# # Moving the beta addition from GpSimd to VectorE, and reordering the VectorE prologue and first-block loop

A Trainium2 kernel in raw Bass, reviewed for correctness before it was run.

## The reference

~~~python
import numpy as np
import jax
import jax.numpy as jnp
def _softmax(x, axis=-1):
    return jax.nn.softmax(x, axis=axis)
def _gelu(x):
    return jax.nn.gelu(x, approximate=True)
def _silu(x):
    return jax.nn.silu(x)
def _sigmoid(x):
    return jax.nn.sigmoid(x)
def _layernorm(x, axis=-1, eps=1e-05):
    m = jnp.mean(x, axis=axis, keepdims=True)
    v = jnp.var(x, axis=axis, keepdims=True)
    return (x - m) / jnp.sqrt(v + eps)
def _scatter_add(tgt, idx, src, axis=0):
    return tgt.at[idx].add(src)
def _segment_sum(src, seg, n):
    return jax.ops.segment_sum(src, seg, n)
kernel_name = 'mk_adj_preln_d2_adj_r2_517814'
def setup_inputs(seed: int=0):
    np.random.seed(seed)
    _w = jnp.asarray
    def _rec_inputs():
        import jax
        import jax.numpy as jnp
        _gk = jax.random.key(seed)
        x = 0.0001732 + 1 * jax.random.normal(jax.random.fold_in(_gk, 1), (5120, 64), jnp.float32)
        _a = jax.random.bernoulli(jax.random.fold_in(_gk, 2), 0.0015625, (5120, 5120))
        _af = _a.astype(jnp.float32)
        _af = _af * jax.random.uniform(jax.random.fold_in(_gk, 3), (5120, 5120), jnp.float32, 0.05, 0.02)
        adj = _af
        return (x, adj)
    x, adj = _rec_inputs()
    def _L0_gnn_setup():
        import jax, jax.numpy as jnp
        import numpy as np
        N_USERS = 2048
        N_ITEMS = 3072
        EMB = 64
        LN_EPS = 1e-05
        key = jax.random.key(seed)
        ks = jax.random.split(key, 10)
        N = N_USERS + N_ITEMS
        ego = jax.random.normal(ks[0], (N, EMB), jnp.float32)
        adj = (jax.random.uniform(ks[1], (N, N), jnp.float32) < 0.01).astype(jnp.float32) * 0.02
        xav = float(np.sqrt(6.0 / (EMB + EMB)))
        W_u = jax.random.uniform(ks[2], (EMB, EMB), jnp.float32, -xav, xav)
        W_i = jax.random.uniform(ks[3], (EMB, EMB), jnp.float32, -xav, xav)
        diag_u = jax.random.uniform(ks[4], (N_USERS,), jnp.float32, 0.99, 1.01)
        diag_i = jax.random.uniform(ks[5], (N_ITEMS,), jnp.float32, 0.99, 1.01)
        par_u = jax.random.uniform(ks[6], (2,), jnp.float32, 0.0, 0.99)
        par_i = jax.random.uniform(ks[7], (2,), jnp.float32, 0.0, 0.99)
        ln_gamma = jnp.ones((EMB,), jnp.float32)
        ln_beta = jnp.zeros((EMB,), jnp.float32)
        return {'ego_embeddings': ego, 'adj': adj, 'W_u': W_u, 'diag_u': diag_u, 'par_u': par_u, 'W_i': W_i, 'diag_i': diag_i, 'par_i': par_i, 'ln_gamma': ln_gamma, 'ln_beta': ln_beta}
    _L0_gnn_all = _L0_gnn_setup()
    _L0_gnn_in = {k: v for k, v in _L0_gnn_all.items() if k in ('W_u', 'diag_u', 'par_u', 'W_i', 'diag_i', 'par_i', 'ln_gamma', 'ln_beta')}
    del _L0_gnn_all
    def _L1_gnn_setup():
        import jax, jax.numpy as jnp
        import numpy as np
        N = 8192
        F = 64
        O = 64
        key = jax.random.key(seed)
        k1, k2, k3 = jax.random.split(key, 3)
        features = jax.random.normal(k1, (N, F), dtype=jnp.float32)
        adj = jax.random.uniform(k2, (N, N), dtype=jnp.float32)
        W = jax.random.normal(k3, (O, 2 * F), dtype=jnp.float32)
        return {'features': features, 'adj': adj, 'W': W}
    _L1_gnn_all = _L1_gnn_setup()
    _L1_gnn_in = {k: v for k, v in _L1_gnn_all.items() if k in ('W',)}
    del _L1_gnn_all
    return {'x': x, 'adj': adj, 'L0_gnn_W_u': _L0_gnn_in['W_u'], 'L0_gnn_diag_u': _L0_gnn_in['diag_u'], 'L0_gnn_par_u': _L0_gnn_in['par_u'], 'L0_gnn_W_i': _L0_gnn_in['W_i'], 'L0_gnn_diag_i': _L0_gnn_in['diag_i'], 'L0_gnn_par_i': _L0_gnn_in['par_i'], 'L0_gnn_ln_gamma': _L0_gnn_in['ln_gamma'], 'L0_gnn_ln_beta': _L0_gnn_in['ln_beta'], 'L1_gnn_W': _L1_gnn_in['W']}
def reference(x, adj, L0_gnn_W_u, L0_gnn_diag_u, L0_gnn_par_u, L0_gnn_W_i, L0_gnn_diag_i, L0_gnn_par_i, L0_gnn_ln_gamma, L0_gnn_ln_beta, L1_gnn_W):
    import jax
    import jax.numpy as jnp
    def _L0_gnn_ref(ego_embeddings, adj, W_u, diag_u, par_u, W_i, diag_i, par_i, ln_gamma, ln_beta):
        import jax, jax.numpy as jnp
        import numpy as np
        N_USERS = 2048
        N_ITEMS = 3072
        EMB = 64
        LN_EPS = 1e-05
        nu = diag_u.shape[0]
        res = ego_embeddings
        ego_u = ego_embeddings[:nu]
        ego_i = ego_embeddings[nu:]
        u = par_u[0] * par_u[1] * (diag_u[:, None] * ego_u @ W_u) + ego_u
        i = par_i[0] * par_i[1] * (diag_i[:, None] * ego_i @ W_i) + ego_i
        e = jnp.concatenate([u, i], axis=0)
        h = adj @ (adj.T @ e)
        mu = jnp.mean(h, axis=-1, keepdims=True)
        var = jnp.var(h, axis=-1, keepdims=True)
        out = (h - mu) * jax.lax.rsqrt(var + LN_EPS) * ln_gamma + ln_beta + res
        return out
    def _L1_gnn_ref(features, adj, W):
        import jax, jax.numpy as jnp
        import numpy as np
        N = 8192
        F = 64
        O = 64
        deg = jnp.sum(adj, axis=1, keepdims=True)
        neigh = adj @ features / (deg + 1.0)
        data = jnp.concatenate([features, neigh], axis=-1)
        return data @ W.T
    h = jnp.maximum(_layernorm(x, axis=-1), 0.0)
    x = x + _L0_gnn_ref(h, adj, L0_gnn_W_u, L0_gnn_diag_u, L0_gnn_par_u, L0_gnn_W_i, L0_gnn_diag_i, L0_gnn_par_i, L0_gnn_ln_gamma, L0_gnn_ln_beta)
    h = jnp.maximum(_layernorm(x, axis=-1), 0.0)
    x = x + _L1_gnn_ref(h, adj, L1_gnn_W)
    return x
_drawn_inputs = setup_inputs
def setup_inputs(seed=0):
    import zlib
    import numpy as np
    out = dict(_drawn_inputs(seed))
    spreads = {'L0_gnn_ln_gamma': (1.0, 0.2), 'L0_gnn_ln_beta': (0.0, 0.1)}
    factors = {}
    for name, (base, spread) in spreads.items():
        noise = np.random.default_rng([zlib.crc32(name.encode()), seed]).standard_normal(out[name].shape)
        drawn = base * np.exp(spread * noise) if base else spread * noise
        out[name] = jnp.asarray(drawn.astype(out[name].dtype))
    for name, factor in factors.items():
        out[name] = (out[name] * factor).astype(out[name].dtype)
    return out
~~~

## The kernel before

This version passed the check below.

~~~python
from contextlib import ExitStack
import concourse.bass as bass
from concourse import mybir
F32 = mybir.dt.float32
F32R = mybir.dt.float32r
BF16 = mybir.dt.bfloat16
ALU = mybir.AluOpType
ACT = mybir.ActivationFunctionType
AX = mybir.AxisListType
P = 128
N = 5120
D = 64
EPS = 1e-5
NT = N // P
BANK = 512
W = 256
CB = W // P
NB = N // W
Y = BANK // P
NU = NT // Y
SLOTS = 10
G = BANK // D
NG = NT // G
UT = 2048 // P
WUI = 0
WBD = WUI + 4 * D
DIAG = WBD + 4 * D
PAR = DIAG + NT
GAM = PAR + 4
BET = GAM + D
SMALL = BET + D
IN_PSUM = [0, 2, 4, 6]
IN_SBUF = [g for g in range(NU) if g not in IN_PSUM]
NS = len(IN_SBUF)
RES = NB - 1
BU = NB - 1
assert NU % SLOTS == 0 and NB % SLOTS == 0 and NU % 2 == 0 and BU % 2 == 1
def build(nc, x, units, units_T, small, out):
    with ExitStack() as ctx:
        def sb(name, shape, dt=F32):
            return ctx.enter_context(nc.sbuf_tensor(name, shape, dt))
        def sem(name):
            return ctx.enter_context(nc.semaphore(name))
        kept = sb("kept", [P, 2, CB, N], F32R)
        nat = sb("nat", [P, SLOTS, Y * W])
        ring = sb("ring", [P, 4, 2, BANK], F32R)
        eg = sb("eg", [P, NT, 2, D], F32R)
        hT = sb("hT", [P, N])
        xr = sb("xr", [P, NT, D])
        tT = sb("tT", [P, W])
        th = sb("th", [P, CB, 2, D], F32R)
        yT = sb("yT", [P, BANK])
        ident = sb("ident", [P, P])
        twoid = sb("twoid", [P, D])
        zeros = sb("zeros", [P, BANK], BF16)
        degp = sb("degp", [P, NT, NB])
        rdeg = sb("rdeg", [P, 3, NT])
        coef = sb("coef", [P, NT])
        parp = sb("parp", [P, 2])
        sm = sb("sm", [P, SMALL])
        eps = sb("eps", [P, 1])
        first = sb("first", [P, 1])
        fb = sb("fb", [P, 2, G, D])
        fT = sb("fT", [P, G // 2, P])
        st = sb("st", [P, 4, G, 6])
        mv = sb("mv", [P, 4, G, 2])
        sd = sb("sd", [P, 4, G])
        rs = sb("rs", [P, 4, G])
        nm = sb("nm", [P, 2, G])
        wui = sm[:, WUI:WBD].rearrange("p (w h d) -> p w h d", w=2, h=2)
        wbd = sm[:, WBD:DIAG].rearrange("p (h m) -> p h m", h=2)
        par = sm[:, PAR:GAM].rearrange("p (w n) -> p w n", w=2)
        gam, bet = sm[:, GAM:BET], sm[:, BET:SMALL]
        h0 = hT[:, 0:NT * D].rearrange("p (k d) -> p k d", d=D)
        hn = hT[:].rearrange("p (c q) -> p c q", c=NG)[:, :, 0:G * D]
        hn = hn.rearrange("p c (y d) -> p c y d", d=D)
        ps = ctx.enter_context(nc.psum_tensor("ps", [P, 8 * BANK], F32))
        ACC, TB, TR = 4, 5, 6
        YG, HB, FB = 2, 5, 7
        BACC, BFIN = 0, 6
        def bank(b, n=BANK):
            return ps[:, b * BANK:b * BANK + n]
        def tiles(b, n=G):
            return bank(b, n * D).rearrange("p (y d) -> p y d", d=D)
        yg = ps[:, YG * BANK:(YG + 2) * BANK].rearrange("p (y m d) -> p y m d", m=2, d=D)
        x_landed = [sem(f"x_landed{g}") for g in range(NG)]
        small_landed = sem("small_landed")
        landed = [sem(f"landed{s}") for s in range(SLOTS)]
        stored = sem("stored")
        consts = sem("consts")
        vec = sem("vec")
        pool_own = sem("pool_own")
        h0_var = sem("h0_var")
        h0_sd = sem("h0_sd")
        h0_ready = sem("h0_ready")
        h0_T = sem("h0_T")
        h0T_ready = sem("h0T_ready")
        hw_done = sem("hw_done")
        ef_ready = sem("ef_ready")
        eh_ready = sem("eh_ready")
        e_ready = sem("e_ready")
        xh_ready = sem("xh_ready")
        xrb_ready = sem("xrb_ready")
        nat_h = sem("nat_h")
        nat_l = sem("nat_l")
        t_summed = sem("t_summed")
        t_copied = sem("t_copied")
        t_turned = sem("t_turned")
        t_high = sem("t_high")
        t_ready = sem("t_ready")
        h_summed = sem("h_summed")
        h_added = sem("h_added")
        h_copied = sem("h_copied")
        piece_T = sem("piece_T")
        piece_h = [sem(f"piece_h{c}") for c in range(CB)]
        piece_l = sem("piece_l")
        h_turned = sem("h_turned")
        hn_var = sem("hn_var")
        hn_sd = sem("hn_sd")
        h_centred = sem("h_centred")
        x2_ready = sem("x2_ready")
        x2_var = sem("x2_var")
        x2_sd = sem("x2_sd")
        x2_rs = sem("x2_rs")
        f_ready = sem("f_ready")
        f_T = sem("f_T")
        fT_ready = sem("fT_ready")
        y_done = sem("y_done")
        gh_ready = sem("gh_ready")
        g_ready = sem("g_ready")
        b_h = sem("b_h")
        b_l = [sem(f"b_l{c}") for c in range(CB)]
        b_used = sem("b_used")
        y_summed = sem("y_summed")
        y_copied = sem("y_copied")
        y_turned = sem("y_turned")
        y_scaled = sem("y_scaled")
        final = sem("final")
        block = ctx.enter_context(nc.Block())
        def landed_a(i, g):
            return (i * (NU // SLOTS) + g // SLOTS + 1) * 16
        def landed_b(r, u):
            per = NB // SLOTS - (u % SLOTS == SLOTS - 1)
            return (NB * NU // SLOTS + r * per + u // SLOTS + 1) * 16
        def rows_of(dram, n):
            return dram[n * P:(n + 1) * P, :] if isinstance(n, int) else dram[bass.ds(n * P, P), :]
        def parts(u, c):
            return ring[:, u % 2 * CB + c]
        def b_units(s):
            us = [u for u in range((s - 2) * 4, (s - 1) * 4) if 0 <= u < BU]
            return [us[n:n + 1] for n in range(4)]
        def h_units(s):
            return range(Y + 4 * s, min(Y + 4 * s + 4, NU))
        def row_groups(engine, steps):
            with engine.Fori(0, (NU - 2) // 2) as m:
                steps(2 * m + 1, 1)
                steps(2 * m + 2, 0)
            steps(NU - 1, 1)
        @block.sync
        def _(sp):
            def load_x(g):
                sp.dma_start(xr[:, g * G:(g + 1) * G, :], x[:, g * G:(g + 1) * G, :]).then_inc(x_landed[g], 16)
            def load_a(i, g):
                if not (isinstance(i, int) and i == 0 and g < SLOTS):
                    sp.wait_ge(piece_T, (i * NU + g - SLOTS + 1) * CB)
                sp.dma_start(nat[:, g % SLOTS], rows_of(units, i * NU + g)).then_inc(landed[g % SLOTS], 16)
            def load_b(r, u):
                if isinstance(r, int) and r == 0 and u < SLOTS:
                    sp.wait_ge(piece_T, (NB * NU + u - SLOTS + 1) * CB)
                else:
                    back = SLOTS if u >= SLOTS else BU if u == SLOTS - 1 else BU - SLOTS
                    for c in range(CB):
                        sp.wait_ge(b_l[c], r * BU + u - back + 1)
                sp.dma_start(nat[:, u % SLOTS], rows_of(units_T, r * BU + u)).then_inc(landed[u % SLOTS], 16)
            load_x(0)
            sp.dma_start(sm[:], small).then_inc(small_landed, 16)
            load_a(0, 0)
            load_x(1)
            load_a(0, 1)
            load_x(2)
            load_a(0, 2)
            load_x(3)
            load_a(0, 3)
            load_x(4)
            for g in range(4, NU):
                load_a(0, g)
            with sp.Fori(1, NB) as i:
                for g in range(NU):
                    load_a(i, g)
            for u in range(BU):
                load_b(0, u)
            with sp.Fori(1, NU) as r:
                for u in range(BU):
                    load_b(r, u)
        @block.gpsimd
        def _(pool):
            nc.gpsimd.memset(ident[:], 0.0).then_inc(pool_own, 1)
            nc.gpsimd.memset(twoid[:], 0.0).then_inc(pool_own, 1)
            nc.gpsimd.memset(zeros[:], 0.0).then_inc(consts, 1)
            nc.gpsimd.memset(eps[:], EPS).then_inc(consts, 1)
            pool.wait_ge(pool_own, 2)
            nc.gpsimd.affine_select(out=ident[:], in_=ident[:], compare_op=ALU.not_equal, fill=1.0, base=0,
                                    pattern=[[-1, P]], channel_multiplier=1).then_inc(consts, 1)
            nc.gpsimd.affine_select(out=twoid[:], in_=twoid[:], compare_op=ALU.not_equal, fill=1.0, base=0,
                                    pattern=[[-1, D]], channel_multiplier=1).then_inc(pool_own, 1)
            pool.wait_ge(pool_own, 3)
            nc.gpsimd.affine_select(out=twoid[:], in_=twoid[:], compare_op=ALU.not_equal, fill=1.0, base=-D,
                                    pattern=[[-1, D]], channel_multiplier=1).then_inc(consts, 1)
            own = 3
            def low(i, g):
                for p in range(2):
                    pool.wait_ge(nat_h, (i * NU + g) * 2 + p + 1)
                    a = (2 * g + p) % 4
                    nc.gpsimd.tensor_tensor(ring[:, a, 1, :],
                                            nat[:, g % SLOTS, p * BANK:(p + 1) * BANK],
                                            ring[:, a, 0, :].bitcast(F32),
                                            ALU.subtract).then_inc(nat_l, 1)
            pool.wait_ge(small_landed, 16)
            low(0, 0)
            low(0, 1)
            for g in range(NG):
                ks = slice(g * G, g * G + G)
                for n in (2 * g + 2, 2 * g + 3):
                    low(n // NU, n % NU)
                pool.wait_ge(xh_ready, g + 1)
                nc.gpsimd.tensor_tensor(xr[:, ks, :], xr[:, ks, :], bet.unsqueeze(1).to_broadcast([P, G, D]),
                                        ALU.add).then_inc(xrb_ready, 1)
            for g in range(2, NU):
                low(1, g)
            with pool.Fori(2, NB) as i:
                for g in range(NU):
                    low(i, g)
            pool.wait_ge(xrb_ready, NG)
            def b_low(u):
                pool.wait_ge(b_h, u * CB + 2)
                nc.gpsimd.tensor_tensor(parts(u, 1)[:, 1, :], nat[:, u % SLOTS, BANK:2 * BANK],
                                        parts(u, 1)[:, 0, :].bitcast(F32), ALU.subtract).then_inc(b_l[1], 1)
            for s in range(NG + 2):
                first, *others = b_units(s)
                for u in first:
                    b_low(u)
                if s < NG:
                    ks = slice(s * G, s * G + G)
                    pool.wait_ge(h_centred, s + 1)
                    nc.gpsimd.tensor_tensor(hn[:, s], hn[:, s], rs[:, s % 2, :].unsqueeze(2).to_broadcast([P, G, D]),
                                            ALU.mult).then_inc(pool_own, 1)
                    pool.wait_ge(pool_own, own + 1)
                    nc.gpsimd.tensor_tensor(hn[:, s], hn[:, s], gam.unsqueeze(1).to_broadcast([P, G, D]),
                                            ALU.mult).then_inc(pool_own, 1)
                    own += 2
                    pool.wait_ge(pool_own, own)
                    nc.gpsimd.tensor_tensor(xr[:, ks, :], xr[:, ks, :], hn[:, s], ALU.add).then_inc(x2_ready, 1)
                for us in others:
                    for u in us:
                        b_low(u)
        @block.tensor
        def _(pe):
            pe.wait_ge(consts, 4)
            pe.wait_ge(small_landed, 16)
            def h0_turn(g):
                pe.wait_ge(h0_ready, g + 1)
                if g >= 1:
                    pe.wait_ge(h0T_ready, g)
                for y in range(G // 2):
                    mm = nc.tensor.transpose(bank(2)[:, y * P:(y + 1) * P], h0[:, g * G + 2 * y:g * G + 2 * y + 2, :],
                                             ident[:])
                mm.then_inc(h0_T, 1)
            def h0_w(g):
                pe.wait_ge(h0T_ready, g + 1)
                if g >= 1:
                    pe.wait_ge(ef_ready, g)
                who = 0 if g * G < UT else 1
                for y in range(G):
                    mm = nc.tensor.matmul(bank(3)[:, y * D:(y + 1) * D], fT[:, y // 2, :], wui[:, who, y % 2, :],
                                          start=True, stop=True)
                mm.then_inc(hw_done, 1)
            def sum_t(i, g):
                n = i * NU + g
                if g == 0 and not (isinstance(i, int) and i == 0):
                    pe.wait_ge(t_copied, i)
                for y in range(Y):
                    if y % 2 == 0:
                        pe.wait_ge(nat_l, n * 2 + y // 2 + 1)
                    a = (2 * g + y // 2) % 4
                    for s in range(2):
                        mm = nc.tensor.matmul(bank(TB, W), eg[:, g * Y + y, :, :], ring[:, a, s, (y % 2) * W:(y % 2 + 1) * W],
                                              start=(g == 0 and y == 0 and s == 0),
                                              stop=(g == NU - 1 and y == Y - 1 and s == 1), skip_group_check=True)
                mm.then_inc(t_summed, 1)
            def turn_t(i):
                pe.wait_ge(t_copied, i + 1)
                if not (isinstance(i, int) and i == 0):
                    pe.wait_ge(h_added, i * NS)
                for c in range(CB):
                    mm = nc.tensor.matmul(bank(ACC)[:, c * D:(c + 1) * D], tT[:, c * P:(c + 1) * P], twoid[:],
                                          start=True, stop=True)
                mm.then_inc(t_turned, 1)
            def sum_h(i, g):
                n = i * NU + g
                pe.wait_ge(piece_l, (n + 1) * CB)
                if g == 0:
                    pe.wait_ge(t_ready, i + 1)
                if g in IN_PSUM:
                    to = bank(IN_PSUM.index(g))
                else:
                    to = bank(ACC)
                    if IN_SBUF.index(g) > 0:
                        pe.wait_ge(h_added, i * NS + IN_SBUF.index(g))
                for c in range(CB):
                    for s in range(2):
                        mm = nc.tensor.matmul(to, th[:, c, :, :], kept[:, s, c, g * BANK:(g + 1) * BANK],
                                              start=(g in IN_SBUF and c == 0 and s == 0),
                                              stop=(g in IN_SBUF and c == CB - 1 and s == 1), skip_group_check=True)
                mm.then_inc(h_summed, 1)
            def turn_unit(i, g):
                n = i * NU + g
                for c in range(CB):
                    if not (isinstance(i, int) and n == 0):
                        pe.wait_ge(piece_l, (n - 1) * CB + c + 1)
                    for y in range(Y):
                        mm = nc.tensor.transpose(bank(TR + c)[:, y * P:(y + 1) * P],
                                                 nat[:, g % SLOTS, y * W + c * P:y * W + (c + 1) * P], ident[:])
                    mm.then_inc(piece_T, 1)
            def block_steps(i):
                for g in range(NU):
                    sum_t(i, g)
                    sum_h(i - 1, g)
                    turn_unit(i, g)
                turn_t(i)
            for g in range(2):
                h0_turn(g)
                h0_w(g)
            for k in range(NG):
                pe.wait_ge(e_ready, k + 1)
                sum_t(0, 2 * k)
                if k + 2 < NG:
                    h0_turn(k + 2)
                turn_unit(0, 2 * k)
                if k + 2 < NG:
                    h0_w(k + 2)
                sum_t(0, 2 * k + 1)
                turn_unit(0, 2 * k + 1)
            turn_t(0)
            pe.wait_ge(ef_ready, NG)
            for b in range(len(IN_PSUM)):
                nc.tensor.matmul(bank(b), zeros[:, 0:P], zeros[:], start=True, stop=False, skip_group_check=True)
            with pe.Fori(1, NB) as i:
                block_steps(i)
            def turn_h(c):
                units = range((c + 1) * G // Y)
                pe.wait_ge(h_copied, len([g for g in units if g in IN_PSUM]))
                pe.wait_ge(h_added, (NB - 1) * NS + len([g for g in units if g in IN_SBUF]))
                if c >= 2:
                    pe.wait_ge(h_centred, c - 1)
                elif c == 1:
                    pe.wait_ge(piece_l, NB * NU * CB)
                for y in range(G):
                    k = c * G + y
                    mm = nc.tensor.matmul(bank(HB + c % 2)[:, y * D:(y + 1) * D], hT[:, k * P:(k + 1) * P], twoid[:],
                                          start=True, stop=True)
                mm.then_inc(h_turned, 1)
            def f_turn(c):
                pe.wait_ge(f_ready, c + 1)
                if c >= 1:
                    pe.wait_ge(fT_ready, c)
                for y in range(G // 2):
                    mm = nc.tensor.transpose(bank(FB)[:, y * P:(y + 1) * P], fb[:, c % 2, 2 * y:2 * y + 2, :], ident[:])
                mm.then_inc(f_T, 1)
            def f_w(c):
                pe.wait_ge(fT_ready, c + 1)
                if c >= 1:
                    pe.wait_ge(g_ready, c)
                else:
                    pe.wait_ge(h_copied, len(IN_PSUM))
                for y in range(G):
                    mm = nc.tensor.matmul(ps[:, YG * BANK + y * P:YG * BANK + (y + 1) * P], fT[:, y // 2, :],
                                          wbd[:, y % 2, :], start=True, stop=True)
                mm.then_inc(y_done, 1)
            def b_sum(r, u, odd=0):
                for c in range(CB):
                    pe.wait_ge(b_l[c], r * BU + u + 1)
                    for s in range(2):
                        mm = nc.tensor.matmul(bank(BACC + odd), eg[:, u * CB + c, :, :], parts(u + odd, c)[:, s, :],
                                              start=(u == 0 and c == 0 and s == 0), stop=False,
                                              skip_group_check=True)
                    mm.then_inc(b_used, 1)
            def b_kept(r, odd=0):
                for c in range(CB):
                    for s in range(2):
                        rows = slice(r * BANK, (r + 1) * BANK) if isinstance(r, int) else bass.ds(r * BANK, BANK)
                        mm = nc.tensor.matmul(bank(BACC + odd), eg[:, RES * CB + c, :, :], kept[:, s, c, rows],
                                              start=False, stop=(c == CB - 1 and s == 1), skip_group_check=True)
                mm.then_inc(y_summed, 1)
            def b_finish(r):
                pe.wait_ge(y_copied, r + 1)
                if not (isinstance(r, int) and r == 0):
                    pe.wait_ge(y_scaled, r)
                for y in range(Y):
                    mm = nc.tensor.matmul(bank(BFIN)[:, y * D:(y + 1) * D], yT[:, y * P:(y + 1) * P], twoid[:],
                                          start=True, stop=True)
                mm.then_inc(y_turned, 1)
            for g in range(Y):
                sum_h(NB - 1, g)
            turn_h(0)
            turn_h(1)
            for s in range(NG + 2):
                b = b_units(s)
                if b[0]:
                    pe.wait_ge(g_ready, s - 1)
                for u in b[0]:
                    b_sum(0, u)
                for g in h_units(s):
                    sum_h(NB - 1, g)
                if 0 <= s - 1 < NG:
                    f_turn(s - 1)
                if s + 2 < NG:
                    turn_h(s + 2)
                if 0 <= s - 1 < NG:
                    f_w(s - 1)
                for u in b[1] + b[2] + b[3]:
                    b_sum(0, u)
            b_kept(0)
            def group_steps(r, odd):
                for u in range(BU):
                    b_sum(r, u, odd)
                    if u == 3:
                        b_finish(r - 1)
                b_kept(r, odd)
            row_groups(pe, group_steps)
            b_finish(NU - 1)
        @block.scalar
        def _(act):
            act.wait_ge(consts, 4)
            def h0_std(g):
                act.wait_ge(h0_var, g + 1)
                nc.scalar.activation(sd[:, g % 2, :], mv[:, g % 2, :, 1], ACT.Sqrt, bias=eps[:]).then_inc(h0_sd, 1)
            def h0T_copy(g):
                act.wait_ge(h0_T, g + 1)
                if g >= 1:
                    act.wait_ge(hw_done, g)
                nc.scalar.copy(fT[:], bank(2).rearrange("p (y r) -> p y r", r=P)).then_inc(h0T_ready, 1)
            def e_high(g):
                act.wait_ge(ef_ready, g + 1)
                nc.scalar.copy(eg[:, g * G:(g + 1) * G, 0, :], fb[:, g % 2, :, :]).then_inc(eh_ready, 1)
            def high(i, g):
                act.wait_ge(landed[g % SLOTS], landed_a(i, g))
                if not (isinstance(i, int) and i == 0 and g < 2):
                    act.wait_ge(t_summed, i * NU + g - 1)
                for y in range(Y):
                    a = (2 * g + y // 2) % 4
                    ins = nc.scalar.activation(ring[:, a, 0, (y % 2) * W:(y % 2 + 1) * W], nat[:, g % SLOTS, y * W:(y + 1) * W],
                                               ACT.Copy, accum_out=degp[:, g * Y + y, bass.ds(i, 1)])
                    if y % 2 == 1:
                        ins.then_inc(nat_h, 1)
            def keep_high(i, g):
                for c in range(0 if isinstance(i, int) and i == 0 else 1, CB):
                    act.wait_ge(piece_T, (i * NU + g) * CB + c + 1)
                    nc.scalar.copy(kept[:, 0, c, g * BANK:(g + 1) * BANK], bank(TR + c)).then_inc(piece_h[c], 1)
            def copy_t(i):
                act.wait_ge(t_summed, (i + 1) * NU)
                if not (isinstance(i, int) and i == 0):
                    act.wait_ge(t_turned, i)
                nc.scalar.copy(tT[:], bank(TB, W)).then_inc(t_copied, 1)
            def t_split(i):
                act.wait_ge(t_turned, i + 1)
                nc.scalar.copy(th[:, :, 0, :], tiles(ACC, CB)).then_inc(t_high, 1)
            def block_steps(i, more=True):
                for g in range(NU):
                    if g < NU - 2:
                        high(i, g + 2)
                    elif more:
                        high(i + 1, g + 2 - NU)
                    if g == NU - 1:
                        copy_t(i)
                    keep_high(i, g)
                t_split(i)
            nc.scalar.activation(first[:], eps[:], ACT.Sqrt)
            h0_std(0)
            h0_std(1)
            h0T_copy(0)
            high(0, 0)
            h0_std(2)
            high(0, 1)
            h0T_copy(1)
            e_high(0)
            h0_std(3)
            e_high(1)
            for k in range(NG):
                if k + 2 < NG:
                    h0T_copy(k + 2)
                for g in (2 * k, 2 * k + 1):
                    high(*((0, g + 2) if g < NU - 2 else (1, g + 2 - NU)))
                    if g == NU - 1:
                        copy_t(0)
                    keep_high(0, g)
                    if g % 2 == 0 and k + 4 < NG:
                        h0_std(k + 4)
                    if g % 2 == 1 and k + 2 < NG:
                        e_high(k + 2)
            t_split(0)
            with act.Fori(1, NB - 1) as i:
                block_steps(i)
            block_steps(NB - 1, more=False)
            def copy_h(g):
                act.wait_ge(h_summed, (NB - 1) * NU + g + 1)
                nc.scalar.copy(hT[:, g * BANK:(g + 1) * BANK], bank(IN_PSUM.index(g))).then_inc(h_copied, 1)
            def std(c, which, have, give):
                act.wait_ge(have, c + 1)
                nc.scalar.activation(sd[:, which, :], mv[:, which, :, 1], ACT.Sqrt, bias=eps[:]).then_inc(give, 1)
            def b_high(r, u, odd=0):
                act.wait_ge(landed[u % SLOTS], landed_b(r, u))
                if isinstance(r, int) and r == 0 and u < 2:
                    act.wait_ge(t_summed, NB * NU)
                for c in range(CB):
                    if not (isinstance(r, int) and r == 0 and u < 2):
                        act.wait_ge(b_used, (r * BU + u - 2) * CB + c + 1)
                    nc.scalar.copy(parts(u + odd, c)[:, 0, :], nat[:, u % SLOTS, c * BANK:(c + 1) * BANK]
                                   ).then_inc(b_h, 1)
            def make_f(c):
                act.wait_ge(x2_rs, c + 1)
                if c >= 2:
                    act.wait_ge(f_T, c - 1)
                for y in range(G):
                    a = nc.scalar.activation(fb[:, c % 2, y, :], xr[:, c * G + y, :], ACT.Relu,
                                             bias=nm[:, c % 2, y:y + 1], scale=rs[:, 2 + c % 2, y:y + 1])
                a.then_inc(f_ready, 1)
            for g in range(Y):
                if g in IN_PSUM:
                    copy_h(g)
            std(0, 0, hn_var, hn_sd)
            for s in range(NG + 2):
                b = b_units(s)
                for u in b[0]:
                    b_high(0, u)
                if 0 <= s - 1 < NG:
                    make_f(s - 1)
                for g in h_units(s):
                    if g in IN_PSUM:
                        copy_h(g)
                for u in b[1]:
                    b_high(0, u)
                if s + 1 < NG:
                    std(s + 1, (s + 1) % 2, hn_var, hn_sd)
                if 0 <= s - 1 < NG:
                    act.wait_ge(f_T, s)
                    if s > 1:
                        act.wait_ge(y_done, s - 1)
                    nc.scalar.copy(fT[:], bank(FB).rearrange("p (y r) -> p y r", r=P)).then_inc(fT_ready, 1)
                for u in b[2]:
                    b_high(0, u)
                if s < NG:
                    std(s, 2 + s % 2, x2_var, x2_sd)
                if 0 <= s - 1 < NG:
                    act.wait_ge(y_done, s)
                    nc.scalar.copy(eg[:, (s - 1) * G:s * G, 0, :], yg[:, :, 1, :]).then_inc(gh_ready, 1)
                for u in b[3]:
                    b_high(0, u)
            def copy_y(r, odd):
                act.wait_ge(y_summed, r + 1)
                if not (isinstance(r, int) and r == 0):
                    act.wait_ge(y_turned, r)
                nc.scalar.copy(yT[:], bank(BACC + odd)).then_inc(y_copied, 1)
            def store(r):
                act.wait_ge(final, r + 1)
                ks = slice(r * Y, (r + 1) * Y) if isinstance(r, int) else bass.ds(r * Y, Y)
                act.dma_start(out[:, ks, :], xr[:, ks, :]).then_inc(stored, 16)
            def group_steps(r, odd):
                for u in range(BU):
                    b_high(r, u, odd)
                    if u == 1:
                        copy_y(r - 1, 1 - odd)
                    if u == 12:
                        store(r - 1)
            row_groups(act, group_steps)
            copy_y(NU - 1, 1)
            store(NU - 1)
            act.wait_ge(stored, 16 * NU)
        @block.vector
        def _(dve):
            own = [0]
            def link(ins):
                own[0] += 1
                ins.then_inc(vec, 1)
                dve.wait_ge(vec, own[0])
            def moments(src, which, give):
                for y in range(G):
                    ins = nc.vector.bn_stats(st[:, which, y, :], src[:, y, :])
                link(ins)
                for y in range(G):
                    ins = nc.vector.bn_aggr(mv[:, which, y, :], st[:, which, y, :])
                ins.then_inc(give, 1)
            def reciprocal(which, have, c):
                dve.wait_ge(have, c + 1)
                link(nc.vector.reciprocal(rs[:, which, :], sd[:, which, :]))
            def h0_moments(g):
                dve.wait_ge(x_landed[g], 16)
                moments(xr[:, g * G:(g + 1) * G, :], g % 2, h0_var)
            def h0_normal(g):
                ks = slice(g * G, (g + 1) * G)
                mean, inv = (a.unsqueeze(2).to_broadcast([P, G, D]) for a in (mv[:, g % 2, :, 0], rs[:, g % 2, :]))
                reciprocal(g % 2, h0_sd, g)
                link(nc.vector.tensor_tensor(h0[:, ks, :], xr[:, ks, :], mean, ALU.subtract))
                nc.vector.scalar_tensor_tensor(out=h0[:, ks, :], in0=h0[:, ks, :], scalar=0.0, in1=inv,
                                               op0=ALU.max, op1=ALU.mult).then_inc(h0_ready, 1)
            def make_e(g):
                ks = slice(g * G, (g + 1) * G)
                dve.wait_ge(hw_done, g + 1)
                dve.wait_ge(h0_ready, g + 1)
                e = fb[:, g % 2, :, :]
                link(nc.vector.tensor_tensor(e, tiles(3), coef[:, ks].unsqueeze(2).to_broadcast([P, G, D]), ALU.mult))
                nc.vector.tensor_tensor(e, e, h0[:, ks, :], ALU.add).then_inc(ef_ready, 1)
            def e_low(g):
                ks = slice(g * G, (g + 1) * G)
                dve.wait_ge(ef_ready, g + 1)
                dve.wait_ge(eh_ready, g + 1)
                nc.vector.tensor_tensor(eg[:, ks, 1, :], fb[:, g % 2, :, :], eg[:, ks, 0, :].bitcast(F32), ALU.subtract
                                        ).then_inc(e_ready, 1)
            def keep_low(i, g):
                to = slice(g * BANK, (g + 1) * BANK)
                for c in range(CB):
                    if c == 0 and not (isinstance(i, int) and i == 0):
                        dve.wait_ge(piece_T, (i * NU + g) * CB + 1)
                        nc.vector.tensor_copy(kept[:, 0, 0, to], bank(TR)).then_inc(piece_h[0], 1)
                    dve.wait_ge(piece_h[c], i * NU + g + 1)
                    nc.vector.tensor_tensor(kept[:, 1, c, to], bank(TR + c), kept[:, 0, c, to].bitcast(F32),
                                            ALU.subtract).then_inc(piece_l, 1)
            def add_h(i, g):
                if g not in IN_SBUF:
                    return
                dve.wait_ge(h_summed, i * NU + g + 1)
                to = hT[:, g * BANK:(g + 1) * BANK]
                if isinstance(i, int) and i == 0:
                    nc.vector.tensor_copy(to, bank(ACC)).then_inc(h_added, 1)
                else:
                    nc.vector.tensor_tensor(to, bank(ACC), to, ALU.add).then_inc(h_added, 1)
            def t_split(i):
                dve.wait_ge(t_high, i + 1)
                nc.vector.tensor_tensor(th[:, :, 1, :], tiles(ACC, CB), th[:, :, 0, :].bitcast(F32), ALU.subtract
                                        ).then_inc(t_ready, 1)
            def block_steps(i):
                for g in range(NU):
                    add_h(i - 1, g)
                    keep_low(i, g)
                t_split(i)
            h0_moments(0)
            h0_moments(1)
            h0_normal(0)
            dve.wait_ge(small_landed, 16)
            link(nc.vector.tensor_tensor(parp[:], par[:, :, 0], par[:, :, 1], ALU.mult))
            nc.vector.tensor_scalar(coef[:, 0:UT], sm[:, DIAG:DIAG + UT], parp[:, 0:1], None, ALU.mult)
            link(nc.vector.tensor_scalar(coef[:, UT:NT], sm[:, DIAG + UT:DIAG + NT], parp[:, 1:2], None, ALU.mult))
            h0_normal(1)
            h0_moments(2)
            make_e(0)
            e_low(0)
            h0_normal(2)
            make_e(1)
            h0_moments(3)
            e_low(1)
            for k in range(NG):
                if k + 3 < NG:
                    h0_normal(k + 3)
                if k + 4 < NG:
                    h0_moments(k + 4)
                keep_low(0, 2 * k)
                if k + 2 < NG:
                    make_e(k + 2)
                keep_low(0, 2 * k + 1)
                if k + 2 < NG:
                    e_low(k + 2)
                ks = slice(k * G, (k + 1) * G)
                nc.vector.tensor_tensor(xr[:, ks, :], xr[:, ks, :], h0[:, ks, :], ALU.add).then_inc(xh_ready, 1)
            t_split(0)
            dve.wait_ge(xrb_ready, NG)
            block_steps(1)
            with dve.Fori(2, NB) as i:
                block_steps(i)
            def b_low(r, u, odd=0):
                for c in range(1 if isinstance(r, int) and r == 0 else CB):
                    dve.wait_ge(b_h, (r * BU + u) * CB + c + 1)
                    nc.vector.tensor_tensor(parts(u + odd, c)[:, 1, :], nat[:, u % SLOTS, c * BANK:(c + 1) * BANK],
                                            parts(u + odd, c)[:, 0, :].bitcast(F32), ALU.subtract).then_inc(b_l[c], 1)
            def x2_factors(c):
                reciprocal(2 + c % 2, x2_sd, c)
                if c >= 2:
                    dve.wait_ge(f_ready, c - 1)
                nc.vector.scalar_tensor_tensor(out=nm[:, c % 2, :], in0=mv[:, 2 + c % 2, :, 0], scalar=-1.0,
                                               in1=rs[:, 2 + c % 2, :], op0=ALU.mult, op1=ALU.mult).then_inc(x2_rs, 1)
            dve.wait_ge(nat_h, NB * NU * 2)
            link(nc.vector.tensor_reduce(rdeg[:, 0, :], degp[:], AX.X, ALU.add))
            link(nc.vector.tensor_scalar(rdeg[:, 1, :], rdeg[:, 0, :], 1.0, None, ALU.add))
            link(nc.vector.reciprocal(rdeg[:, 2, :], rdeg[:, 1, :]))
            for g in range(Y):
                add_h(NB - 1, g)
            def h_moments(c):
                dve.wait_ge(h_turned, c + 1)
                moments(tiles(HB + c % 2), c % 2, hn_var)
            h_moments(0)
            for s in range(NG + 2):
                b = b_units(s)
                if s < NG:
                    reciprocal(s % 2, hn_sd, s)
                    nc.vector.tensor_tensor(hn[:, s], tiles(HB + s % 2),
                                            mv[:, s % 2, :, 0].unsqueeze(2).to_broadcast([P, G, D]),
                                            ALU.subtract).then_inc(h_centred, 1)
                for u in b[0]:
                    b_low(0, u)
                for g in h_units(s):
                    add_h(NB - 1, g)
                if s + 1 < NG:
                    h_moments(s + 1)
                for u in b[1]:
                    b_low(0, u)
                if s < NG:
                    dve.wait_ge(x2_ready, s + 1)
                    moments(xr[:, s * G:(s + 1) * G, :], 2 + s % 2, x2_var)
                for u in b[2]:
                    b_low(0, u)
                if s < NG:
                    x2_factors(s)
                if 0 <= s - 1 < NG:
                    dve.wait_ge(gh_ready, s)
                    ks = slice((s - 1) * G, s * G)
                    nc.vector.tensor_tensor(eg[:, ks, 1, :], yg[:, :, 1, :], eg[:, ks, 0, :].bitcast(F32), ALU.subtract)
                    nc.vector.tensor_tensor(xr[:, ks, :], yg[:, :, 0, :], xr[:, ks, :], ALU.add).then_inc(g_ready, 1)
                for u in b[3]:
                    b_low(0, u)
            dve.wait_ge(b_l[1], BU)
            def finish(r):
                dve.wait_ge(y_turned, r + 1)
                ks = slice(r * Y, (r + 1) * Y) if isinstance(r, int) else bass.ds(r * Y, Y)
                if not (isinstance(r, int) and r == 0):
                    dve.wait_ge(final, r)
                v = fb[:, 0, 0:Y, :]
                nc.vector.tensor_tensor(v, tiles(BFIN, Y), rdeg[:, 2, ks].unsqueeze(2).to_broadcast([P, Y, D]),
                                        ALU.mult).then_inc(y_scaled, 1)
                dve.wait_ge(y_scaled, r + 1)
                nc.vector.tensor_tensor(xr[:, ks, :], v, xr[:, ks, :], ALU.add).then_inc(final, 1)
            def group_steps(r, odd):
                for u in range(BU):
                    b_low(r, u, odd)
                    if u == 8:
                        finish(r - 1)
            row_groups(dve, group_steps)
            finish(NU - 1)
def laid_out(x, adj, L0_gnn_W_u, L0_gnn_diag_u, L0_gnn_par_u, L0_gnn_W_i, L0_gnn_diag_i, L0_gnn_par_i,
             L0_gnn_ln_gamma, L0_gnn_ln_beta, L1_gnn_W):
    import numpy as np
    adj = np.asarray(adj)
    small = np.zeros((P, SMALL), np.asarray(x).dtype)
    for n, w in enumerate((L0_gnn_W_u, L0_gnn_W_i)):
        small[0:D, WUI + 2 * n * D:WUI + (2 * n + 1) * D] = w
        small[D:P, WUI + (2 * n + 1) * D:WUI + (2 * n + 2) * D] = w
    for m in range(2):
        wt = np.asarray(L1_gnn_W)[:, m * D:(m + 1) * D].T
        small[0:D, WBD + m * D:WBD + (m + 1) * D] = wt
        small[D:P, WBD + (2 + m) * D:WBD + (3 + m) * D] = wt
    small[:, DIAG:PAR] = np.concatenate([L0_gnn_diag_u, L0_gnn_diag_i]).reshape(NT, P).T
    small[:, PAR:PAR + 2] = L0_gnn_par_u
    small[:, PAR + 2:GAM] = L0_gnn_par_i
    small[:, GAM:BET] = L0_gnn_ln_gamma
    small[:, BET:SMALL] = L0_gnn_ln_beta
    return {
        "x": np.ascontiguousarray(np.asarray(x).reshape(NT, P, D).transpose(1, 0, 2)),
        "units": np.ascontiguousarray(adj.reshape(NU, Y, P, NB, W).transpose(3, 0, 2, 1, 4)).reshape(NB * NU * P, Y * W),
        "units_T": np.ascontiguousarray(
            adj.reshape(NU, BANK, NB, CB, P)[:, :, :BU].transpose(0, 2, 4, 3, 1)).reshape(NU * BU * P, CB * BANK),
        "small": small,
    }
def kernel(**inputs):
    import numpy as _np
    import concourse.bacc as _bacc
    from concourse import mybir as _mybir
    from concourse.bass_utils import run_bass_kernel_spmd as _run
    nc = _bacc.Bacc("TRN2", target_bir_lowering=False, num_devices=1)
    arrays, args = {}, []
    for name, a in laid_out(**inputs).items():
        arrays[f"in_{name}"] = a
        args.append(nc.dram_tensor(f"in_{name}", a.shape, _mybir.dt.from_np(a.dtype), kind="ExternalInput").ap())
    args.append(nc.dram_tensor("out", (P, NT, D), _mybir.dt.float32, kind="ExternalOutput").ap())
    build(nc, *args)
    r = _run(nc, [arrays], core_ids=[0])
    out = _np.asarray(r.results[0]["out"])
    return _np.ascontiguousarray(out.transpose(1, 0, 2)).reshape(N, D)
~~~

## The change

The change relieves GpSimd during the first adjacency block. GpSimd now runs an unbroken sequence of `low` splits, and VectorE forms `x + h0 + beta` itself in a new `residual(g)` helper. In the first-block loop, VectorE takes `keep_low(0, 2 * k)` first so that the transposed banks are freed sooner, and it does the layer-norm moments and residuals at the end of each trip. The first tile group is also normalised before the second group's moments, so TensorE can begin earlier.

~~~diff
--- before.py
+++ after.py
@@ -98,9 +98,8 @@
         hw_done = sem("hw_done")
         ef_ready = sem("ef_ready")
         eh_ready = sem("eh_ready")
         e_ready = sem("e_ready")
-        xh_ready = sem("xh_ready")
         xrb_ready = sem("xrb_ready")
         nat_h = sem("nat_h")
         nat_l = sem("nat_l")
         t_summed = sem("t_summed")
@@ -214,24 +213,17 @@
                     nc.gpsimd.tensor_tensor(ring[:, a, 1, :],
                                             nat[:, g % SLOTS, p * BANK:(p + 1) * BANK],
                                             ring[:, a, 0, :].bitcast(F32),
                                             ALU.subtract).then_inc(nat_l, 1)
-            pool.wait_ge(small_landed, 16)
             low(0, 0)
             low(0, 1)
-            for g in range(NG):
-                ks = slice(g * G, g * G + G)
-                for n in (2 * g + 2, 2 * g + 3):
-                    low(n // NU, n % NU)
-                pool.wait_ge(xh_ready, g + 1)
-                nc.gpsimd.tensor_tensor(xr[:, ks, :], xr[:, ks, :], bet.unsqueeze(1).to_broadcast([P, G, D]),
-                                        ALU.add).then_inc(xrb_ready, 1)
-            for g in range(2, NU):
-                low(1, g)
+            for n in range(2, 2 * NU):
+                low(n // NU, n % NU)
             with pool.Fori(2, NB) as i:
                 for g in range(NU):
                     low(i, g)
             pool.wait_ge(xrb_ready, NG)
+            pool.wait_ge(small_landed, 16)
             def b_low(u):
                 pool.wait_ge(b_h, u * CB + 2)
                 nc.gpsimd.tensor_tensor(parts(u, 1)[:, 1, :], nat[:, u % SLOTS, BANK:2 * BANK],
                                         parts(u, 1)[:, 0, :].bitcast(F32), ALU.subtract).then_inc(b_l[1], 1)
@@ -614,8 +606,12 @@
                 dve.wait_ge(ef_ready, g + 1)
                 dve.wait_ge(eh_ready, g + 1)
                 nc.vector.tensor_tensor(eg[:, ks, 1, :], fb[:, g % 2, :, :], eg[:, ks, 0, :].bitcast(F32), ALU.subtract
                                         ).then_inc(e_ready, 1)
+            def residual(g):
+                v = xr[:, g * G:(g + 1) * G, :]
+                link(nc.vector.tensor_tensor(v, v, h0[:, g * G:(g + 1) * G, :], ALU.add))
+                nc.vector.tensor_tensor(v, v, bet.unsqueeze(1).to_broadcast([P, G, D]), ALU.add).then_inc(xrb_ready, 1)
             def keep_low(i, g):
                 to = slice(g * BANK, (g + 1) * BANK)
                 for c in range(CB):
                     if c == 0 and not (isinstance(i, int) and i == 0):
@@ -642,10 +638,10 @@
                     add_h(i - 1, g)
                     keep_low(i, g)
                 t_split(i)
             h0_moments(0)
+            h0_normal(0)
             h0_moments(1)
-            h0_normal(0)
             dve.wait_ge(small_landed, 16)
             link(nc.vector.tensor_tensor(parp[:], par[:, :, 0], par[:, :, 1], ALU.mult))
             nc.vector.tensor_scalar(coef[:, 0:UT], sm[:, DIAG:DIAG + UT], parp[:, 0:1], None, ALU.mult)
             link(nc.vector.tensor_scalar(coef[:, UT:NT], sm[:, DIAG + UT:DIAG + NT], parp[:, 1:2], None, ALU.mult))
@@ -657,20 +653,20 @@
             make_e(1)
             h0_moments(3)
             e_low(1)
             for k in range(NG):
+                keep_low(0, 2 * k)
                 if k + 3 < NG:
                     h0_normal(k + 3)
-                if k + 4 < NG:
-                    h0_moments(k + 4)
-                keep_low(0, 2 * k)
                 if k + 2 < NG:
                     make_e(k + 2)
                 keep_low(0, 2 * k + 1)
                 if k + 2 < NG:
                     e_low(k + 2)
-                ks = slice(k * G, (k + 1) * G)
-                nc.vector.tensor_tensor(xr[:, ks, :], xr[:, ks, :], h0[:, ks, :], ALU.add).then_inc(xh_ready, 1)
+                if k + 4 < NG:
+                    h0_moments(k + 4)
+                for g in ([], [], [0], [1, 2], [3, 4])[k]:
+                    residual(g)
             t_split(0)
             dve.wait_ge(xrb_ready, NG)
             block_steps(1)
             with dve.Fori(2, NB) as i:
~~~

## The check

The check is the build for the chip, then a run in the instruction-level simulator with its race detector on. The run must end, and the outputs must be finite and agree with the reference within bounds. The ways it can end:

A. it passes
B. a data race: two accesses to the same memory (SBUF, PSUM or DRAM) that nothing orders, a PSUM bank conflict among them
C. a semaphore race: a wait that different increments can meet, or an increment or clear that is not ordered with a wait and can change what the wait sees
D. deadlock or hang: instructions wait on each other for ever, whether the build finds the cycle, the simulator stops, or the run times out
E. NaN or inf turns up in an output or on the way
F. wrong values: finite, but they differ from the reference by more than the check allows
G. a read of memory that was never written or still holds another tile's data, or an access out of bounds
H. the build refuses the kernel: no space, an operand or instruction that the hardware rules do not allow, or a check of the builder such as low-precision accumulation
I. the chip stops the program with an error

## The review, before the run

The constants are NT = 40, G = 8, NG = 5, NU = 10, NB = 20 and CB = 2. The Trainium skill's big-picture page says that each engine runs its own instruction stream and that engines meet only through semaphores. A reordering on VectorE must therefore still fit the unchanged wait order on ScalarE.

**Prologue: safe.**
- `h0_normal(0)` now precedes `h0_moments(1)`. It needs `h0_sd` >= 1, which `h0_std(0)` gives after `h0_var` = 1.
- `h0_std(1)` needs `h0_var` = 2, which follows without a cycle.
- Before the loop VectorE runs moments 0 to 3, so `h0_var` stands at 4.
- `make_e(0)`, `e_low(0)`, `make_e(1)` and `e_low(1)` get `hw_done` and `eh_ready` in order.

**First-block loop, k = 0: the place that deserves the least trust.**
- ScalarE, unchanged, runs `h0T_copy(2)`, `high(0, 2)`, `keep_high(0, 0)`. Then `if g % 2 == 0 and k + 4 < NG: h0_std(k + 4)` calls `h0_std(4)`. After that come `high(0, 3)`, `keep_high(0, 1)` and `e_high(2)`.
- `h0_std(4)` begins with `act.wait_ge(h0_var, g + 1)`, so it needs `h0_var` >= 5. Only `h0_moments(4)` supplies the fifth increment.
- VectorE now runs `keep_low(0, 0)`, `h0_normal(3)`, `make_e(2)`, `keep_low(0, 1)`, `e_low(2)`, and only then `h0_moments(4)`.
- `keep_low(0, 1)` executes `dve.wait_ge(piece_h[c], i * NU + g + 1)`, which is `piece_h[0]` >= 2. In block 0 only ScalarE increments it, and `keep_high(0, 0)` brings it to 1. The second increment belongs to `keep_high(0, 1)`, behind `h0_std(4)`.

So ScalarE waits for `h0_var` = 5 while VectorE waits for `piece_h[0]` = 2, and each increment sits behind the other wait. `e_low(2)` would also block, because it needs `eh_ready` = 3 from `e_high(2)`, later still on ScalarE.

No other engine can break the cycle, because nothing else increments either semaphore.
- TensorE finishes `turn_unit(0, 1)`, then stops in `turn_unit(0, 2)` on `piece_l` >= 3.
- GpSimd stops in `low(0, 3)`, because `high(0, 3)` never runs.
- The load queue stops on `piece_T`.

In the version before, `h0_moments(k + 4)` stood ahead of `keep_low(0, 2 * k)`, so `h0_var` reached 5 before VectorE needed `keep_high(0, 1)`.

**The rest of the change: checked and safe.**
- GpSimd `low`: `range(2, 2 * NU)` gives the same n = 2 to 19 in the same order as before, so the `nat_l` counts match.
- `small_landed` on GpSimd: the wait moved to before `gam` is read, and the earlier loops no longer use `sm`. VectorE waits for `small_landed` before `residual` reads `bet`.
- `residual` on `xr`: the first add is passed through `link`, so the second reads finished data. All `h0_normal` reads of `xr` come earlier; the last is `h0_normal(4)` at k = 1.
- `residual` on `h0`: `residual(0)` follows `make_e(4)` at k = 2, which waits for `h0_ready` >= 5.
- Group coverage: `([], [], [0], [1, 2], [3, 4])` covers each group once, so `xrb_ready` reaches 5. Both `dve.wait_ge(xrb_ready, NG)` and `pool.wait_ge(xrb_ready, NG)` can be met.
- `hT`: `add_h(0, g)` overwrites the `h0` view only after that `xrb_ready` wait.
- Removing `xh_ready` leaves no waiter behind.
- Numerics: `(x + h0) + bet` keeps the same order of additions. The operands' shapes are the ones GpSimd used.

No earlier race or uninitialised read appears before the block at k = 0.

Chances: A 2%, B 1%, C 1%, D 94%, E 0.5%, F 0.5%, G 0.5%, H 0.3%, I 0.2%.

Forecast: D

## The result

The version deadlocked.

~~~text
DeadlockException: Deadlock detected!
simulate(): machine quiescent with 36 timeline(s) still parked — deadlock:
  core 0 I-2373: parked on SemWait { wait: SyncWait { sync_type: semaphore, id: 120, ant_name: Some("h0_var"), wait_mode: sem_ge_imm, wait_value: Some(5), wait_reg: None }, receive_overhead_ns: 8 }
  core 0 I-2375: parked on DeviceAcquire { device: Engine { engine: Activation, component: WAIT_STAGE }, role: OTHER, parts: DeviceParts { mask: 65535, mode: 0 } }
  core 0 I-3945: parked on SemWait { wait: SyncWait { sync_type: semaphore, id: 141, ant_name: Some("piece_h0"), wait_mode: sem_ge_imm, wait_value: Some(2), wait_reg: None }, receive_overhead_ns: 7 }
  core 0 I-3947: parked on DeviceAcquire { device: Engine { engine: DVE, component: WAIT_STAGE }, role: OTHER, parts: DeviceParts { mask: 65535, mode: 0 } }
  core 0 I-3949: parked on DeviceAcquire { device: Engine { engine: DVE, component: WAIT_STAGE }, role: OTHER, parts: DeviceParts { mask: 65535, mode: 0 } }
  core 0 I-5186: parked on SemWait { wait: SyncWait { sync_type: semaphore, id: 140, ant_name: Some("piece_T"), wait_mode: sem_ge_reg, wait_value: None, wait_reg: Some("SP_tmp_103") }, receive_overhead_ns: 0 }
  core 0 I-524: parked on SemWait { wait: SyncWait { sync_type: semaphore, id: 130, ant_name: Some("nat_h"), wait_mode: sem_ge_imm, wait_value: Some(7), wait_reg: None }, receive_overhead_ns: 35 }
  core 0 I-526: parked on DeviceAcquire { device: Engine { engine: Pool, component: WAIT_STAGE }, role: OTHER, parts: DeviceParts { mask: 65535, mode: 0 } }
  core 0 I-528: parked on DeviceAcquire { device: Engine { engine: Pool, component: WAIT_STAGE }, role: OTHER, parts: DeviceParts { mask: 65535, mode: 0 } }
  core 0 I-530: parked on DeviceAcquire { device: Engine { engine: Pool, component: WAIT_STAGE }, role: OTHER, parts: DeviceParts { mask: 65535, mode: 0 } }
  core 0 I-532: parked on DeviceAcquire { device: Engine { engine: Pool, component: WAIT_STAGE }, role: OTHER, parts: DeviceParts { mask: 65535, mode: 0 } }
  core 0 I-534: parked on DeviceAcquire { device: Engine { engine: Pool, component: WAIT_STAGE }, role: OTHER, parts: DeviceParts { mask: 65535, mode: 0 } }
  core 0 I-536: parked on DeviceAcquire { device: Engine { engine: Pool, component: WAIT_STAGE }, role: OTHER, parts: DeviceParts { mask: 65535, mode: 0 } }
  core 0 I-538: parked on DeviceAcquire { device: Engine { engine: Pool, component: WAIT_STAGE }, role: OTHER, parts: DeviceParts { mask: 65535, mode: 0 } }
[cut]
~~~

## The repair

A later version passed the same check. Against the failing version:

~~~diff
--- before.py
+++ after.py
@@ -485,10 +485,10 @@
                     if g == NU - 1:
                         copy_t(0)
                     keep_high(0, g)
-                    if g % 2 == 0 and k + 4 < NG:
-                        h0_std(k + 4)
-                    if g % 2 == 1 and k + 2 < NG:
-                        e_high(k + 2)
+                if k + 2 < NG:
+                    e_high(k + 2)
+                if k + 4 < NG:
+                    h0_std(k + 4)
             t_split(0)
             with act.Fori(1, NB - 1) as i:
                 block_steps(i)
~~~

## Why

**The fault.** Two instruction streams came to depend on each other when VectorE's order changed in the first-block loop and ScalarE's did not. The counts below are for trip k = 0.

Before the loop, VectorE has run `h0_moments` for groups 0 to 3. Each increments `h0_var` once, so the semaphore stands at 4.

ScalarE runs this trip in code order:
1. `h0T_copy(2)`
2. `high(0, 2)`
3. `keep_high(0, 0)`
4. `h0_std(4)`
5. `high(0, 3)`
6. `keep_high(0, 1)`
7. `e_high(2)`

VectorE, after the change, runs:
1. `keep_low(0, 0)`
2. `h0_normal(3)`
3. `make_e(2)`
4. `keep_low(0, 1)`
5. `e_low(2)`
6. `h0_moments(4)`

ScalarE's fourth step executes `act.wait_ge(h0_var, g + 1)` with g = 4 and needs 5. The fifth increment is VectorE's sixth step, behind `keep_low(0, 1)`.

VectorE's fourth step executes `dve.wait_ge(piece_h[c], i * NU + g + 1)` and needs `piece_h[0]` >= 2. In block 0 only ScalarE increments `piece_h[0]`. `keep_high(0, 0)` brings it to 1, and the second increment is ScalarE's sixth step, behind `h0_std(4)`. Each waiter stands ahead of the increment that the other needs.

The message shows both waits: `h0_var` with `wait_value: Some(5)` and `piece_h0` with `wait_value: Some(2)`. The instructions parked just after them are held at the wait stages of Activation and DVE.

The rest is downstream. GpSimd is parked on `nat_h` at 7. That is `low(0, 3)` with p = 0, since (0 * 10 + 3) * 2 + 0 + 1 = 7, and `high(0, 3)` stands behind `h0_std(4)`. The load queue is parked on `piece_T` through a register.

In the version before, `h0_moments(k + 4)` preceded both `keep_low` calls, so `h0_var` reached 5 without help from ScalarE's later steps.

**The repair.** It takes `h0_std(k + 4)` out of the g loop and puts it after `e_high(k + 2)`. ScalarE now runs `high(0, 3)`, `keep_high(0, 1)` and `e_high(2)` first, none of which needs `h0_var` = 5. VectorE then passes `keep_low(0, 1)` and `e_low(2)`, runs `h0_moments(4)`, and releases `h0_std(4)`. The cycle is removed from the program, so this is a cure.

The place behind `e_high` also matters. `e_low(2)` waits for `eh_ready` >= 3 and precedes `h0_moments(4)`, so `h0_std(4)` ahead of `e_high(2)` would still form a cycle (not run).

`e_high(k + 2)` itself does not move in issue order. It already followed `keep_high` of the odd g, which ends the loop. The guard `k + 4 < NG` holds only at k = 0, so only one call changes place.

The consumer of the new result is `h0_normal(4)`, after `keep_low(0, 2)` on trip k = 1. That `keep_low` needs `keep_high(0, 2)`, which ScalarE reaches after `h0_std(4)`, so the later trip adds no cycle.

`residual`, the GpSimd `low` loop, the moved `small_landed` wait and the prologue order have nothing to do with the deadlock. They stand unchanged in the version that passed.

**Not settled.** The printed list is cut, so TensorE's parked instruction is not visible, and the register value of the `piece_T` wait is not shown. Putting `h0_moments(k + 4)` back ahead of `keep_low(0, 2 * k + 1)` on VectorE should also break the cycle (not run).

## On a chip

The fault would hang a chip too: the cycle lies in the semaphore waits of the program, not in a rule of the checker. The Trainium skill's page "Debugging Trainium Hangs" names an unsatisfiable set of semaphore waits as a cause of kernel hangs, and says that an execute which outlives its timeout ends in an error; no chip run is shown.

## The review in hindsight

The review forecast D and named the cycle that the simulator reported. The deciding step was to write out both engines' orders for k = 0, including the unchanged ScalarE loop, and to put numbers on the waits: "So ScalarE waits for `h0_var` = 5 while VectorE waits for `piece_h[0]` = 2, and each increment sits behind the other wait." Both values appear in the message.

Its downstream claims for GpSimd and the load queue also match: the parked `nat_h` wait for 7 is `low(0, 3)`, and a `piece_T` wait is parked. Its claim about TensorE follows from the code but lies outside the printed part of the list.

The remark that `e_low(2)` would also block on `e_high(2)` points at why the repair needs `h0_std` behind `e_high`. No real flaw shows.

## What to carry to other kernels

When one engine's program is reordered, write out the unchanged programs of the engines it exchanges semaphores with, for the first trip as well as the steady one. For each wait, find the increment that meets it, and check that no wait ahead of that increment depends on something behind the first wait. Matching totals of increments and waits do not show this: here `h0_var` would have reached 5, but the increment came after a wait that needed the other engine to get past that very value.
